# A change to a kernel

A Trainium2 kernel in Tile for eight cores. Each change is traced through the code before it is run; then its result is given, and at the end why.

## The inputs

From the reference program:

~~~python
kernel_name = 'mk_adj_ffn_d2_adj_r2_d42aa0'
~~~

The reference program's inputs, by name, type and shape, before any split over the cores:

~~~text
x: bfloat16 [8192, 128]
adj: bfloat16 [8192, 8192]
L0_gnn_weight: bfloat16 [257, 128]
L0_gnn_bias: bfloat16 [128]
L0_ffn_router_w: bfloat16 [8, 128]
L0_ffn_w1: bfloat16 [8, 128, 128]
L0_ffn_b1: bfloat16 [8, 128]
L0_ffn_w2: bfloat16 [8, 128, 128]
L0_ffn_b2: bfloat16 [8, 128]
L1_gnn_weight: bfloat16 [128, 128]
L1_gnn_bias: bfloat16 [128]
L1_ffn_Wg: bfloat16 [128, 8]
L1_ffn_bg: bfloat16 [8]
L1_ffn_bias: bfloat16 [8]
L1_ffn_W1: bfloat16 [8, 128, 256]
L1_ffn_b1: bfloat16 [8, 256]
L1_ffn_W2: bfloat16 [8, 256, 128]
L1_ffn_b2: bfloat16 [8, 128]
~~~

## The kernel

This version passes the check below.

~~~python
import contextlib
import concourse.bass as bass
import concourse.tile as tile
from concourse import mybir
from concourse import replica_groups as rg
from concourse.masks import make_identity
BF = mybir.dt.bfloat16
F32 = mybir.dt.float32
U32 = mybir.dt.uint32
ACT = mybir.ActivationFunctionType
ALU = mybir.AluOpType
AX = mybir.AxisListType
GROUP = [list(range(8))]
POOL = [mybir.EngineType.Pool]
def input_shard_spec():
    return {}
def _send(cc, arm, dst, out_ap, in_ap, sem):
    i = rg.get_cc_xor_peer_info(arm.logical, (arm.logical ^ dst) & 7, node_id_4=arm.node_id_4)
    far = rg.dma_engine_bitmask_d2d()
    cc.remote_dma(out_ap, in_ap, remote_sem=sem, pid=i.peer_pid, routing_id=i.peer_routing_id,
                  dma_engine_mask=(i.peer_dma_mask & ~far) or i.peer_dma_mask)
def kernel(tc, ins, outs):
    nc = tc.nc
    A, x, out = ins["adj"], ins["x"], outs[0]
    V, S, G, PE, SP = nc.vector, nc.scalar, nc.gpsimd, nc.tensor, nc.sync
    def mm(o, l, r, start, stop):
        PE.matmul(o, lhsT=l, rhs=r, start=start, stop=stop, skip_group_check=True)
    pid = SP.partition_id()
    rows = [SP.snap(((pid + d) % 8) * 1024) for d in range(5)]
    with (
        tc.sbuf_pool(name="per", bufs=1) as per,
        tc.sbuf_pool(name="wk", bufs=2) as wk,
        tc.psum_pool(name="ps", bufs=1) as pp,
    ):
        BANKS = {"tp": 3, "jb": 2, "ac": 2, "ep": 1}
        def bank(tag):
            return pp.tile([128, 512], F32, name="b" + tag, tag=tag, bufs=BANKS[tag])
        def ptile(shape, dt, name, tag=None, bufs=1):
            return per.tile(shape, dt, name=name, tag=tag or name, bufs=bufs)
        def tok(q):
            return slice(128 * q, 128 * q + 128)
        ring = ptile([128, 9, 2048], BF, "ring")
        def block_src(r, c):
            return A[bass.ds(rows[r], 1024), bass.ds(rows[c], 1024)]
        def load_block(r, c, where):
            src = block_src(r, c).rearrange("(p c t) i -> c p t i", c=4, t=2)
            if isinstance(where, str):
                whole = ptile([128, 4, 2, 1024], BF, f"n{r}{c}{where}", where)
                tiles = [whole[:, k] for k in range(4)]
            else:
                tiles = [ring[:, k, :].rearrange("p (t i) -> p t i", t=2) for k in where]
            for k in range(4):
                SP.dma_start(out=tiles[k], in_=src[k])
            return tiles
        def load_z(r, c, where):
            if isinstance(where, str):
                z = ptile([128, 32, 256], BF, f"z{r}{c}", where)[:]
            else:
                z = ring[:, where : where + 4, :].rearrange("p k (a w) -> p (k a) w", w=256)
            for b in range(4):
                SP.dma_start(out=z[32 * b : 32 * b + 32], in_=block_src(r, c).rearrange("(r a) (b w) -> b r a w", a=32, b=4)[b])
            return z
        def load_x(d, name):
            t = ptile([128, 8, 128], BF, f"x{d}", name)
            SP.dma_start(
                out=t[:].rearrange("p q d -> p (q d)"),
                in_=x[bass.ds(rows[d], 1024), :].rearrange("(p q) d -> p (q d)", q=8),
            )
            return t
        taken = [0]
        def late4(name, shape, dt):
            t = ring[:, taken[0], :]
            taken[0] += 1
            if dt == F32:
                t = t.bitcast(F32)
            if len(shape) == 3:
                return t.rearrange("p (a b) -> p a b", b=shape[2])
            return t.rearrange("p (a b c) -> p a b c", b=shape[2], c=shape[3])
        idf = ptile([128, 128], F32, "idf")
        make_identity(nc, idf[:])
        mhalf = ptile([128, 8], F32, "mhalf")
        G.memset(mhalf[:], -0.5)
        idb = ptile([128, 128], BF, "idb")
        zb = ptile([128, 128], BF, "zb")
        V.memset(zb[:], 0.0)
        ones = ptile([128, 1], BF, "ones")
        V.memset(ones[:], 1.0)
        x0 = load_x(0, "x0")
        nat = {"II": load_block(0, 0, "TIJ4")}
        z1 = load_z(0, 1, 0)
        nat["JI1"] = load_block(1, 0, "TIJ3")
        z2 = load_z(0, 2, 4)
        gw = ins["L0_gnn_weight"]
        wab = ptile([128, 2, 128], BF, "wab")
        S.dma_start(out=wab[:], in_=gw[0:256, :].rearrange("(k p) d -> p k d", k=2))
        wlast = ptile([128, 2, 128], BF, "wlast")
        S.dma_start(out=wlast[:, 0], in_=gw[127, :].partition_broadcast(128))
        S.dma_start(out=wlast[:, 1], in_=gw[255, :].partition_broadcast(128))
        w256 = ptile([128, 128], BF, "w256")
        S.dma_start(out=w256[:], in_=gw[256, :].partition_broadcast(128))
        G.tensor_tensor(out=wab[:], in0=wab[:], in1=wlast[:], op=ALU.subtract)
        S.dma_start(out=wab[127:128, 0, :], in_=ins["L0_gnn_bias"][:].unsqueeze(0))
        wx, wn = wab[:, 0], wab[:, 1]
        small = ptile([128, 128], BF, "small")
        G.memset(small[:], 0.0)
        S.dma_start(out=small[0:8, :], in_=ins["L0_ffn_router_w"][:, :])
        S.dma_start(out=small[8:16, :], in_=ins["L0_ffn_b1"][:, :])
        m0b2 = ptile([128, 128], BF, "m0b2")
        G.memset(m0b2[:], 0.0)
        S.dma_start(out=m0b2[0:8, :], in_=ins["L0_ffn_b2"][:, :])
        m1b2 = ptile([128, 128], BF, "m1b2")
        G.memset(m1b2[:], 0.0)
        S.dma_start(out=m1b2[0:8, :], in_=ins["L1_ffn_b2"][:, :])
        e_ps = bank("ep")
        for _ in range(30):
            mm(e_ps[:, 0:128], zb[:], zb[:], True, True)
        V.tensor_copy(out=idb[:], in_=idf[:])
        def ln_rstd(src, q0, n, name):
            def t(k):
                return wk.tile([128, 8], F32, name=name + k, tag="ln" + k)[:, 0:n]
            st = wk.tile([128, 8, 6], F32, name=name + "st", tag="lnst")
            for q in range(n):
                V.bn_stats(st[:, q, :], src[:, q0 + q, :])
            sm, dm, cv, rs = t("sm"), t("dm"), t("cv"), t("rs")
            V.tensor_tensor(out=dm, in0=st[:, 0:n, 1], in1=st[:, 0:n, 4], op=ALU.subtract)
            V.tensor_tensor(out=cv, in0=st[:, 0:n, 2], in1=st[:, 0:n, 5], op=ALU.add)
            V.tensor_scalar(out=cv, in0=cv, scalar1=1.0 / 128, scalar2=1e-5, op0=ALU.mult, op1=ALU.add)
            V.scalar_tensor_tensor(out=dm, in0=dm, scalar=0.25, in1=dm, op0=ALU.mult, op1=ALU.mult)
            V.tensor_tensor(out=cv, in0=cv, in1=dm, op=ALU.add)
            G.tensor_tensor(out=rs, in0=cv, in1=mhalf[:, 0:n], op=ALU.pow)
            V.tensor_tensor(out=sm, in0=st[:, 0:n, 1], in1=st[:, 0:n, 4], op=ALU.add)
            return sm, rs
        def ln_apply(E, src, dst, q0, n, sm, rs, name, cols=128, s0=None, act=()):
            s0 = q0 if s0 is None else s0
            nm = wk.tile([128, 8], F32, name=name + "nm", tag="lnnm")[:, 0:n]
            E.tensor_tensor(out=nm, in0=sm, in1=rs, op=ALU.mult)
            E.tensor_scalar(out=nm, in0=nm, scalar1=-0.5, scalar2=None, op0=ALU.mult)
            for q in range(n):
                if q in act:
                    S.activation(dst[:, q0 + q, 0:cols], src[:, s0 + q, 0:cols], ACT.Identity, bias=nm[:, q : q + 1], scale=rs[:, q : q + 1])
                    continue
                E.tensor_scalar(out=dst[:, q0 + q, 0:cols], in0=src[:, s0 + q, 0:cols], scalar1=rs[:, q : q + 1], scalar2=nm[:, q : q + 1], op0=ALU.mult, op1=ALU.add)
        xn0 = ptile([128, 8, 128], BF, "xn0")
        G.memset(xn0[:, :, 127:128], 1.0)
        sm, rs = ln_rstd(x0, 0, 8, "l0")
        ln_apply(V, x0, xn0, 0, 8, sm, rs, "l0", 127)
        def spread(dsts, src, name):
            with tc.collective(replica_groups=GROUP, shared_outs=dsts, sems=4, stream=name) as cc:
                for arm in tc.SwitchCoreId(POOL, n=128):
                    for d in (1, 2, 3, 4):
                        _send(cc, arm, (arm.logical - d) % 8, dsts[d - 1], src, cc.sems[d - 1])
                for d in (1, 2, 3, 4):
                    cc.wait_inc(cc.sems[d - 1], 8, acquire=[dsts[d - 1]])
        def flat(t):
            return t.rearrange("p q d -> p (q d)")
        xg = [ptile([128, 8, 128], BF, f"xg{d}") for d in (1, 2, 3, 4)]
        spread([flat(t[:]) for t in xg], flat(xn0[:]), "xn")
        xn = [xn0] + xg
        T = {}
        def tr_unit(b, ci, h):
            if b not in T:
                T[b] = ptile([128, 4, 1024, 2], BF, "T" + b)
            ps = bank("tp")
            for cc in range(2):
                for t in range(2):
                    PE.matmul(
                        ps[:, 256 * cc + 128 * t : 256 * cc + 128 * t + 128],
                        lhsT=nat[b][2 * h + cc][:, t, :].bitcast(F32)[:, ci::4],
                        rhs=idf[:], is_transpose=True, start=True, stop=True, skip_group_check=True,
                    )
            S.copy(out=T[b][:, ci, 512 * h : 512 * h + 512, :].rearrange("p m t -> p (m t)").bitcast(F32), in_=ps[:])
        def tr_list(b, h_outer):
            idx = [(ci, h) for h in range(2) for ci in range(4)] if h_outer else [(ci, h) for ci in range(4) for h in range(2)]
            return [lambda ci=ci, h=h: tr_unit(b, ci, h) for ci, h in idx]
        def tr_dve(b, z):
            T[b] = ptile([128, 4, 1024, 2], BF, "T" + b)
            zu = z.rearrange("p a w -> p (a w)").bitcast(U32).rearrange("p (k q s c) -> p k q s c", k=4, q=8, c=4)
            for c in range(4):
                to = T[b][:, c].rearrange("p m t -> p (m t)").bitcast(U32).rearrange("p (q r k) -> p k q r", q=8, k=4)
                V.transpose(to, zu[:, :, :, :, c])
        def spmm_list(dst, b, feat, first, last, halves=(0, 1), h_outer=False, qs=range(8)):
            idx = [(h, q) for h in halves for q in qs] if h_outer else [(h, q) for q in qs for h in halves]
            def one(h, q):
                return lambda: mm(dst[h][:], feat[:, q, :], T[b][:, q // 2, 512 * h : 512 * h + 512, q % 2], first and q == 0, last and q == 7)
            return [one(h, q) for h, q in idx]
        mm(e_ps[:, 0:16], zb[:, 0:128], zb[:, 0:16], True, False)
        def edge(b, nj, q, accum, engine, groups=(0, 1)):
            c, t = q // 2, q % 2
            P = wk.tile([128, 8, 128], BF, name="P", tag="P", bufs=6)
            sl = slice(4 * groups[0], 4 * groups[-1] + 4)
            po = P[:, sl, :]
            a0 = T[b][:, c, :, t].rearrange("p (q k) -> p q k", q=8)[:, sl, :]
            a1 = nj[c][:, t, :].rearrange("p (k q) -> p q k", q=8)[:, sl, :]
            if engine is G:
                G.tensor_tensor(out=po, in0=a0, in1=a1, op=ALU.mult)
                if accum is not None:
                    S.activation(po, po, ACT.Copy, accum_out=accum[:, q : q + 1])
            else:
                kw = {"accum_out": accum[:, q : q + 1]} if accum is not None else {}
                V.scalar_tensor_tensor(out=po, in0=a0, scalar=1.0, in1=a1, op0=ALU.mult, op1=ALU.mult, **kw)
            def sums():
                for qi in range(sl.start, sl.stop):
                    mm(e_ps[:, qi : qi + 1], P[:, qi, :], ones[:], False, False)
            return sums
        def edges(b, d, pool, ahead=6, groups=(0, 1)):
            accum = msgs[d][:, 512:520] if 0 < d < 4 else None
            nj = nat[f"JI{d}" if d else "II"]
            sums = []
            def issue(q):
                sums.append(edge(b, nj, q, accum, G if q in pool else V, groups))
            def item(q):
                def f():
                    sums[q]()
                    if q + ahead < 8:
                        issue(q + ahead)
                return f
            for q in range(ahead):
                issue(q)
            return [item(q) for q in range(8)]
        acc = [bank("ac"), bank("ac")]
        msgs = {d: ptile([128, 520], F32, f"msg{d}", "msg", 3) for d in (1, 2, 3)}
        def j_list(d):
            jp = [bank("jb"), bank("jb")]
            return jp, spmm_list(jp, f"JI{d}", xn0, True, True)
        def finish_j(d, jp):
            for h in range(2):
                S.copy(out=msgs[d][:, 256 * h : 256 * h + 256].bitcast(BF), in_=jp[h][:])
        def exchange(dst, src, d, name):
            with tc.collective(replica_groups=GROUP, shared_outs=[dst], sems=1, stream=name) as cc:
                for arm in tc.SwitchCoreId(POOL, n=128):
                    _send(cc, arm, (arm.logical + d) % 8, dst, src, cc.sems[0])
                cc.wait_inc(cc.sems[0], 8, acquire=[dst])
        recv = [ptile([128, 520], F32, f"recv0{d}", f"recv{d}") for d in (1, 2, 3)]
        def weave(*lists):
            n = max(len(l) for l in lists)
            for k in range(n):
                for l in lists:
                    for f in l[k * len(l) // n : (k + 1) * len(l) // n]:
                        f()
        def lag(n, items):
            return [lambda: None] * n + items
        fixed = contextlib.ExitStack()
        fixed.enter_context(tc.manual_schedule(engines={mybir.EngineType.PE, mybir.EngineType.DVE, mybir.EngineType.Pool, mybir.EngineType.SP}))
        weave(tr_list("II", True))
        weave(spmm_list(acc, "II", xn0, True, False), edges("II", 0, (1, 3, 5)))
        tr_dve("IJ1", z1)
        nat["JI2"] = load_block(2, 0, (0, 1, 2, 3))
        xnT = ptile([128, 1024], BF, "xnT")
        tps = bank("tp")
        for q in range(8):
            PE.transpose(tps[:].bitcast(BF)[:, q * 128 : q * 128 + 128], xn0[:, q, :], idb[:])
        S.copy(out=xnT[:], in_=tps[:].bitcast(BF))
        tps = bank("tp")
        PE.transpose(tps[:].bitcast(BF)[:, 0:128], small[:], idb[:])
        routerT = ptile([128, 8], BF, "routerT")
        b1T = ptile([128, 8], F32, "b1T")
        V.tensor_copy(out=routerT[:], in_=tps[:].bitcast(BF)[:, 0:8])
        V.tensor_copy(out=b1T[:], in_=tps[:].bitcast(BF)[:, 8:16])
        weave(tr_list("JI1", True))
        jp, jl = j_list(1)
        weave(jl + spmm_list(acc, "IJ1", xn[1], False, False), lag(1, edges("IJ1", 1, (2, 5))))
        finish_j(1, jp)
        exchange(recv[0][:], msgs[1][:], 1, "x01")
        z3 = load_z(0, 3, "TIJ4")
        tr_dve("IJ2", z2)
        nat["JI3"] = load_block(3, 0, (4, 5, 6, 7))
        weave(tr_list("JI2", True), spmm_list(acc, "IJ2", xn[2], False, False))
        jp, jl = j_list(2)
        weave(jl, lag(1, edges("IJ2", 2, (2, 5))))
        finish_j(2, jp)
        exchange(recv[1][:], msgs[2][:], 2, "x02")
        tr_dve("IJ3", z3)
        z4 = load_z(0, 4, 0)
        weave(tr_list("JI3", True), spmm_list(acc, "IJ3", xn[3], False, False))
        jp, jl = j_list(3)
        weave(jl, lag(1, edges("IJ3", 3, (2, 5))))
        finish_j(3, jp)
        exchange(recv[2][:], msgs[3][:], 3, "x03")
        nat["JI4"] = load_block(4, 0, (8, 4, 5, 6))
        tr_dve("IJ4", z4)
        m0w1 = ptile([128, 8, 128], BF, "m0w1", "xg1")
        SP.dma_start(out=m0w1[:], in_=ins["L0_ffn_w1"][:, :, :].rearrange("e d f -> d e f"))
        m0w2 = ptile([128, 8, 128], BF, "m0w2", "xg2")
        SP.dma_start(out=m0w2[:], in_=ins["L0_ffn_w2"][:, :, :].rearrange("e d f -> d e f"))
        def bcast(src, n, name):
            t = ptile([128, n], BF, name)
            SP.dma_start(out=t[:], in_=src.partition_broadcast(128))
            return t
        g1w = ptile([128, 128], BF, "g1w")
        SP.dma_start(out=g1w[:], in_=ins["L1_gnn_weight"][:, :])
        g1b = bcast(ins["L1_gnn_bias"][:], 128, "g1b")
        wgs = ptile([128, 2, 8], BF, "wgs")
        SP.dma_start(out=wgs[:, 0], in_=ins["L1_ffn_Wg"][:, :])
        SP.dma_start(out=wgs[:, 1], in_=ins["L1_ffn_Wg"][127, :].partition_broadcast(128))
        wg = ptile([128, 8], BF, "wg")
        bgs = ptile([128, 2, 8], BF, "bgs")
        SP.dma_start(out=bgs[:, 0], in_=ins["L1_ffn_bg"][:].partition_broadcast(128))
        SP.dma_start(out=bgs[:, 1], in_=ins["L1_ffn_bias"][:].partition_broadcast(128))
        bg = ptile([128, 8], F32, "bg")
        nn = late4("nn", [128, 2, 8, 128], BF)
        sf = late4("sf", [128, 2, 8, 128], BF)
        cmb = late4("cmb", [128, 2, 8, 128], BF)
        x2 = late4("x2", [128, 8, 128], F32)
        m1w1 = late4("m1w1", [128, 8, 256], BF)
        m1w2 = late4("m1w2", [128, 8, 2, 128], BF)
        srecv = [late4(f"srecv{k}", [128, 2, 1024], BF) for k in range(2)]
        cb0 = [ring[:, k : k + 2, :].rearrange("p k (a b) -> p (k a) b", b=512) for k in (7, 4)]
        nT = nn[:, 1].rearrange("p a b -> p (a b)")
        cT = cmb[:, 1].rearrange("p a b -> p (a b)")
        s0, fin = sf[:, 0], sf[:, 1]
        x1 = [ptile([128, 4, 128], F32, f"x1{g}", f"xg{3 + g}") for g in range(2)]
        def transpose4(src, dst, q0, tag="ep"):
            ps = bank(tag)
            pb = ps[:].bitcast(BF)
            for k in range(4):
                PE.transpose(pb[:, k * 128 : k * 128 + 128], src[:, q0 + k, :], idb[:])
            S.copy(out=dst[:, q0 * 128 : q0 * 128 + 512], in_=pb[:, 0:512])
        def top2(lg, g, floor):
            def t(n, shape=(128, 4, 8)):
                return wk.tile(list(shape), F32, name="t2" + n, tag="t2" + n, bufs=2)
            m1, m2, k1, p, den = t("m1", (128, 4)), t("m2", (128, 4)), t("k1"), t("p"), t("dn")
            bc = lambda a: a[:].unsqueeze(2).broadcast_to([128, 4, 8])
            V.tensor_reduce(out=m1[:], in_=lg, axis=AX.X, op=ALU.max)
            V.tensor_tensor(out=p[:], in0=lg, in1=bc(m1), op=ALU.subtract)
            S.activation(den[:], p[:], ACT.Tanh, scale=0.5)
            V.scalar_tensor_tensor(out=k1[:], in0=p[:], scalar=0.0, in1=lg, op0=ALU.is_ge, op1=ALU.bypass)
            V.scalar_tensor_tensor(out=k1[:], in0=k1[:], scalar=-3.0e38, in1=p[:], op0=ALU.mult, op1=ALU.add)
            V.tensor_reduce(out=m2[:], in_=k1[:], axis=AX.X, op=ALU.max)
            V.tensor_tensor(out=k1[:], in0=p[:], in1=bc(m2), op=ALU.is_ge)
            yield
            V.tensor_scalar(out=p[:], in0=den[:], scalar1=-1.0, scalar2=1.0, op0=ALU.mult, op1=ALU.add)
            V.reciprocal(out=p[:], in_=p[:])
            V.scalar_tensor_tensor(out=p[:], in0=den[:], scalar=1.0, in1=p[:], op0=ALU.add, op1=ALU.mult)
            if floor:
                V.tensor_reduce(out=m2[:], in_=p[:], axis=AX.X, op=ALU.add)
            V.tensor_tensor(out=p[:], in0=p[:], in1=k1[:], op=ALU.mult)
            V.tensor_reduce(out=m1[:], in_=p[:], axis=AX.X, op=ALU.add)
            if floor:
                V.scalar_tensor_tensor(out=m1[:], in0=m2[:], scalar=1e-12, in1=m1[:], op0=ALU.mult, op1=ALU.max)
            V.reciprocal(out=m1[:], in_=m1[:])
            V.tensor_tensor(out=cmb[:, 0, 4 * g : 4 * g + 4, 0:8], in0=p[:], in1=bc(m1), op=ALU.mult)
            yield
        def combine_rows(g, b2, y, cb, first=0):
            transpose4(cmb[:, 0], cT, 4 * g, "tp")
            for e in range(first, 8):
                SP.dma_start(out=cb[:, e, :], in_=cT[e : e + 1, 512 * g : 512 * g + 512].unsqueeze(1).broadcast_to([1, 128, 512]))
            for k in range(4):
                mm(y[:, k * 128 : k * 128 + 128], cT[:, (4 * g + k) * 128 : (4 * g + k) * 128 + 128], b2[:], k == 0, False)
        nbT = ptile([128, 1024], BF, "nbT", "msg", 3)
        e = ptile([128, 8], F32, "e")
        dinv = ptile([128, 8], F32, "dinv")
        y0 = {}
        pre = {}
        NB = 3
        def chain0_pre(g):
            pre[g] = bank("tp")
            for k in range(4):
                q = 4 * g + k
                o = pre[g][:, k * 128 : k * 128 + 128]
                mm(o, xnT[:, q * 128 : q * 128 + 128], wx, k == 0, False)
                mm(o, idb[:], x0[:, q, :], False, False)
                for d in range(2):
                    mm(o, recv[d][:, 0:512].bitcast(BF)[:, tok(q)], wn, False, False)
        def chain0(g):
            qs = range(4 * g, 4 * g + 4)
            ps = pre[g]
            S.copy(out=nbT[:, 512 * g : 512 * g + 512], in_=acc[g][:])
            for k, q in enumerate(qs):
                mm(ps[:, k * 128 : k * 128 + 128], recv[2][:, 0:512].bitcast(BF)[:, tok(q)], wn, False, False)
            yield
            for k, q in enumerate(qs):
                mm(ps[:, k * 128 : k * 128 + 128], nbT[:, tok(q)], wn, False, True)
            yield
            sl = slice(4 * g, 4 * g + 4)
            V.tensor_tensor(out=e[:, sl], in0=e_ps[:, sl], in1=er[:, sl], op=ALU.add)
            for k, q in enumerate(qs):
                V.scalar_tensor_tensor(out=x1[g][:, k, :], in0=w256[:], scalar=e[:, q : q + 1], in1=ps[:, k * 128 : k * 128 + 128], op0=ALU.mult, op1=ALU.add)
            sm, rs = ln_rstd(x1[g], 0, 4, f"l1{g}")
            yield
            ln_apply(V, x1[g], nn[:, 0], 4 * g, 4, sm, rs, f"l1{g}", s0=0, act=(1, 3))
            yield
            transpose4(nn[:, 0], nT, 4 * g, "tp")
            yield
            lg = bank("tp")
            for k, q in enumerate(qs):
                mm(lg[:, k * 8 : k * 8 + 8], nT[:, q * 128 : q * 128 + 128], routerT[:], True, True)
            yield
            yield from top2(lg[:, 0:32].rearrange("p (a b) -> p a b", b=8), g, True)
            y0[g] = bank("ac")
            combine_rows(g, m0b2, y0[g], cb0[g], NB)
            yield
            for k, q in enumerate(qs):
                mm(e_ps[:, 8 + q : 9 + q], nbT[:, tok(q)], idb[:, 127:128], False, False)
                for d in range(3):
                    mm(e_ps[:, 8 + q : 9 + q], recv[d][:, 0:512].bitcast(BF)[:, tok(q)], idb[:, 127:128], False, False)
            V.tensor_scalar(out=dinv[:, sl], in0=e_ps[:, 8 + 4 * g : 12 + 4 * g], scalar1=1.0, scalar2=None, op0=ALU.add)
            G.tensor_tensor(out=dinv[:, sl], in0=dinv[:, sl], in1=mhalf[:, 0:4], op=ALU.pow)
            G.tensor_tensor(out=x1[g][:], in0=x1[g][:], in1=nn[:, 0, sl, :], op=ALU.add)
        def drain(gen, n=None):
            k = 0
            for _ in gen:
                k += 1
                if n and k >= n:
                    return True
            return False
        chain0_pre(0)
        chain0_pre(1)
        weave(spmm_list(acc, "IJ4", xn[4], False, True, halves=(0,)), lag(1, edges("IJ4", 4, (2, 5), groups=(0,))))
        er = ptile([128, 8], F32, "er")
        V.tensor_tensor(out=er[:], in0=recv[0][:, 512:520], in1=recv[1][:, 512:520], op=ALU.add)
        V.tensor_tensor(out=er[:], in0=er[:], in1=recv[2][:, 512:520], op=ALU.add)
        G.memset(cmb, 0.0)
        c0, c1 = chain0(0), chain0(1)
        hold = {}
        def moe0_a(i):
            g, e_ = i // 8, i % 8
            hp = bank("jb")
            mm(hp[:], m0w1[:, e_, :], nT[:, 512 * g : 512 * g + 512], True, True)
            if i % 2 == 0:
                hold[i] = hc = wk.tile([128, 1024], BF, name="hc", tag="P", bufs=6)
                hold[i + 1] = hc[:, 512:1024]
                hold[i] = hc[:, 0:512]
            S.activation(hold[i], hp[:], ACT.Gelu, bias=b1T[:, e_ : e_ + 1])
        def moe0_b(i):
            g, e_ = i // 8, i % 8
            if e_ < NB:
                cb = bank("tp")
                for k in range(4):
                    mm(cb[:, k * 128 : k * 128 + 128], cmb[:, 0, 4 * g + k, e_ : e_ + 1].broadcast_to([128, 128]), idb[:], True, True)
                V.tensor_tensor(out=hold[i], in0=hold[i], in1=cb[:], op=ALU.mult)
                return
            V.tensor_tensor(out=hold[i], in0=hold[i], in1=cb0[g][:, e_, :], op=ALU.mult)
        def moe0_c(i):
            g, e_ = i // 8, i % 8
            hc = hold.pop(i)
            for k in range(4):
                mm(y0[g][:, k * 128 : k * 128 + 128], hc[:, k * 128 : k * 128 + 128], m0w2[:, e_, :], False, e_ == 7)
        def chain1(g):
            sl = slice(4 * g, 4 * g + 4)
            V.tensor_tensor(out=x2[:, sl, :], in0=x1[g][:], in1=y0[g][:].rearrange("p (k d) -> p k d", d=128), op=ALU.add)
            sm, rs = ln_rstd(x2, 4 * g, 4, f"l2{g}")
            yield
            V.tensor_tensor(out=rs, in0=rs, in1=dinv[:, sl], op=ALU.mult)
            ln_apply(V, x2, nn[:, 0], 4 * g, 4, sm, rs, f"l2{g}")
            yield
            transpose4(nn[:, 0], nT, 4 * g, "ep")
            yield
            ps = bank("ep")
            for k in range(4):
                q = 4 * g + k
                mm(ps[:, k * 128 : k * 128 + 128], nT[:, q * 128 : q * 128 + 128], g1w[:], True, True)
            S.copy(out=s0[:, sl, :].rearrange("p a b -> p (a b)"), in_=ps[:])
            yield
        d0, d1 = chain1(0), chain1(1)
        def run(fs):
            for f in fs:
                f()
        last = edges("IJ4", 4, (2, 5), 3, groups=(1,))
        m4 = spmm_list(acc, "IJ4", xn[4], False, True, halves=(1,))
        run(m4[:2])
        drain(c0, 1)
        run(m4[2:4])
        drain(c0, 1)
        run(m4[4:])
        drain(c1, 1)
        drain(c0, 1)
        run(last[:3])
        drain(c0, 2)
        run(last[3:5])
        drain(c0, 1)
        moe0_a(0)
        run(last[5:])
        drain(c1, 2)
        moe0_a(1)
        drain(c0, 1)
        drain(c1, 1)
        drain(c0, 1)
        drain(c1, 1)
        drain(c0, 1)
        for i in range(2, 6):
            moe0_a(i)
        drain(c1, 2)
        moe0_b(0)
        moe0_a(6)
        drain(c1, 1)
        moe0_b(1)
        moe0_a(7)
        drain(c1, 1)
        moe0_b(2)
        for i in range(3):
            moe0_c(i)
        drain(c0)
        drain(c1)
        for i in range(3, 17):
            if i + 5 < 16:
                moe0_a(i + 5)
            if i < 16:
                moe0_b(i)
            if i > 3:
                moe0_c(i - 1)
            if i >= 9 and i % 2 == 1:
                drain(d0, 1)
        drain(d0)
        fixed.close()
        G.tensor_tensor(out=wg[:], in0=wgs[:, 0], in1=wgs[:, 1], op=ALU.subtract)
        G.tensor_tensor(out=bg[:], in0=bgs[:, 0], in1=bgs[:, 1], op=ALU.add)
        jps = {1: [bank("jb"), bank("jb")], 2: [bank("tp"), bank("tp")]}
        early = spmm_list(jps[1], "JI1", s0, True, True, qs=range(4)) + spmm_list(jps[2], "JI2", s0, True, True, qs=range(4))
        for k in range(4):
            drain(d1, 1)
            for f in early[4 * k : 4 * k + 4]:
                f()
        drain(d1)
        s0f = s0.rearrange("p a b -> p (a b)")
        srv = [srecv[d // 2][:, d % 2, :] for d in range(4)]
        spread(srv, s0f, "s")
        SP.dma_start(out=m1w1, in_=ins["L1_ffn_W1"][:, :, :].rearrange("e d f -> d e f"))
        for k in range(2):
            m1r = wk.tile([128, 4, 256], BF, name="m1r", tag="P", bufs=6)
            SP.dma_start(out=m1r[:], in_=ins["L1_ffn_W1"][4 * k : 4 * k + 4, 127, :].partition_broadcast(128))
            G.tensor_tensor(out=m1w1[:, 4 * k : 4 * k + 4, :], in0=m1w1[:, 4 * k : 4 * k + 4, :], in1=m1r[:], op=ALU.subtract)
        SP.dma_start(out=m1w1[127:128, :, :], in_=ins["L1_ffn_b1"][:, :].unsqueeze(0))
        SP.dma_start(
            out=m1w2.rearrange("p e k d -> p (e k) d"),
            in_=ins["L1_ffn_W2"][:, :, :].rearrange("e (k f) d -> f (e k) d", k=2),
        )
        recv1 = [ptile([128, 1024], BF, f"recv1{d}", f"recv{d}") for d in (1, 2, 3)]
        for d in (1, 2, 3):
            if d == 3:
                jps[3] = [bank("jb"), bank("jb")]
            for f in spmm_list(jps[d], f"JI{d}", s0, d == 3, True, qs=range(4, 8) if d < 3 else range(8)):
                f()
            msg = ptile([128, 1024], BF, f"msg1{d}", "msg", 3)
            for h in range(2):
                (S.copy if h else V.tensor_copy)(out=msg[:, 512 * h : 512 * h + 512], in_=jps[d][h][:])
            exchange(recv1[d - 1][:], msg[:], d, f"x1{d}")
        G.tensor_tensor(out=x2, in0=x2, in1=g1b[:].unsqueeze(1).broadcast_to([128, 8, 128]), op=ALU.add)
        acc1 = [bank("ac"), bank("ac")]
        feats = [s0] + [t.rearrange("p (a b) -> p a b", b=128) for t in srv]
        main1 = []
        for h in range(2):
            part = []
            for d in range(5):
                part += spmm_list(acc1, "II" if d == 0 else f"IJ{d}", feats[d], d == 0, d == 4, halves=(h,))
            main1.append(part)
        zT = wk.tile([128, 1024], BF, name="zT", tag="P", bufs=6)
        big = [ptile([128, 2, 4096], BF, f"big{g}", f"TJI{1 + g}") for g in range(2)]
        cb1 = [t[:, 1, :].rearrange("p (a b) -> p a b", b=512) for t in big]
        lands = [t[:, 0, 0:3584].rearrange("p (a b) -> p a b", b=512) for t in big]
        for t in lands:
            G.memset(t, 0.0)
        x3 = x1
        y1 = {}
        G.memset(nn[:, 0, :, 127:128], 1.0)
        def chain2(g):
            qs = range(4 * g, 4 * g + 4)
            S.copy(out=zT[:, 512 * g : 512 * g + 512], in_=acc1[g][:])
            ps = bank("tp")
            for k, q in enumerate(qs):
                o = ps[:, k * 128 : k * 128 + 128]
                mm(o, idb[:], s0[:, q, :], k == 0, False)
                for d in range(3):
                    mm(o, recv1[d][:, tok(q)], idb[:], False, False)
            yield
            for k, q in enumerate(qs):
                mm(ps[:, k * 128 : k * 128 + 128], zT[:, tok(q)], idb[:], False, True)
            yield
            for k, q in enumerate(qs):
                V.scalar_tensor_tensor(out=x3[g][:, k, :], in0=ps[:, k * 128 : k * 128 + 128], scalar=dinv[:, q : q + 1], in1=x2[:, q, :], op0=ALU.mult, op1=ALU.add)
            sm, rs = ln_rstd(x3[g], 0, 4, f"l3{g}")
            yield
            ln_apply(V, x3[g], nn[:, 0], 4 * g, 4, sm, rs, f"l3{g}", 127, s0=0)
            yield
            transpose4(nn[:, 0], nT, 4 * g, "tp")
            yield
            lp = bank("ep")
            for k, q in enumerate(qs):
                mm(lp[:, k * 8 : k * 8 + 8], nT[:, q * 128 : q * 128 + 128], wg[:], True, True)
            lg = wk.tile([128, 4, 8], F32, name="lg", tag="lg")
            V.tensor_tensor(out=lg[:], in0=lp[:, 0:32].rearrange("p (a b) -> p a b", b=8), in1=bg[:].unsqueeze(1).broadcast_to([128, 4, 8]), op=ALU.add)
            yield
            yield from top2(lg[:], g, False)
            y1[g] = bank("ac")
            combine_rows(g, m1b2, y1[g], cb1[g])
            yield
        for f in main1[0]:
            f()
        z0, z1 = chain2(0), chain2(1)
        for k in range(10):
            drain(z0, 1)
            for f in main1[1][4 * k : 4 * k + 4]:
                f()
        drain(z0)
        xes = ptile([128, 4, 512], BF, "xes", "TJI3")
        def moe1_a(i):
            g, e_ = i // 8, i % 8
            xe = xes[:, i % 4]
            V.tensor_tensor(out=xe, in0=nT[:, 512 * g : 512 * g + 512], in1=cb1[g][:, e_, :], op=ALU.mult)
            hold[i] = xe
        def moe1_b(i):
            e_ = i % 8
            xe = hold.pop(i)
            hc = wk.tile([128, 1024], BF, name="hc1", tag="P", bufs=6)
            for k in range(2):
                hp = bank("tp" if k else "jb")
                mm(hp[:], m1w1[:, e_, 128 * k : 128 * k + 128], xe, True, True)
                if k == 0 or i % 2:
                    S.activation(hc[:, 512 * k : 512 * k + 512], hp[:], ACT.Relu)
                else:
                    V.tensor_scalar_max(out=hc[:, 512 * k : 512 * k + 512], in0=hp[:], scalar1=0.0)
            hold[i] = hc
        def moe1_c(i):
            g, e_ = i // 8, i % 8
            hc = hold.pop(i)
            for k in range(2):
                for j in range(4):
                    mm(y1[g][:, j * 128 : j * 128 + 128], hc[:, 512 * k + 128 * j : 512 * k + 128 * j + 128], m1w2[:, e_, k, :], False, e_ == 7 and k == 1)
        def gather(g):
            sl = slice(4 * g, 4 * g + 4)
            V.tensor_tensor(out=fin[:, sl, :], in0=x3[g][:], in1=y1[g][:].rearrange("p (k d) -> p k d", d=128), op=ALU.add)
            land = lands[g]
            with tc.collective(replica_groups=GROUP, shared_outs=[land], sems=1, stream=f"fin{g}") as cc:
                for arm in tc.SwitchCoreId(POOL, n=128):
                    r = arm.logical % 8
                    if r:
                        _send(cc, arm, 0, land[:, r - 1, :], flat(fin[:, sl, :]), cc.sems[0])
                    else:
                        cc.wait_entry_barrier(synchronizes=[land])
                        cc.wait_inc(cc.sems[0], 7 * 8, acquire=[land])
            ov = out[:, :].rearrange("(r p q) d -> p r (q d)", r=8, q=8)[:, :, 512 * g : 512 * g + 512]
            SP.dma_start(out=ov[:, 0, :], in_=flat(fin[:, sl, :]))
            SP.dma_start(out=ov[:, 1:8, :], in_=land)
        for i in range(19):
            if i == 7:
                drain(z1)
            if i < 16:
                moe1_a(i)
            if 1 <= i < 17:
                moe1_b(i - 1)
            if 3 <= i:
                moe1_c(i - 3)
            if i < 7:
                drain(z1, 2)
            if i == 11:
                gather(0)
        gather(1)
~~~

## The check

Each version is built for the chip and then run in the instruction-level simulator with its race detector on. The run must end, and the outputs must be finite and agree with the reference within bounds. A version can fail by a data race, a semaphore race, a deadlock, NaN or inf, wrong values, a read of memory that it has not written, or a refusal by the build. The simulator fills memory that was never written with NaN and refuses most reads of bytes that still belong to an earlier tile. Tile gives a tile its slot at its first write; tiles of one tag take their slots in the order in which the code first writes them, while other ready work may be reordered; a deadlock over slots is found when the kernel is built.

## Change 1, to the kernel above

~~~diff
--- before.py
+++ after.py
@@ -106,44 +106,51 @@
         S.dma_start(out=small[0:8, :], in_=ins["L0_ffn_router_w"][:, :])
         S.dma_start(out=small[8:16, :], in_=ins["L0_ffn_b1"][:, :])
         m0b2 = ptile([128, 128], BF, "m0b2")
-        G.memset(m0b2[:], 0.0)
         S.dma_start(out=m0b2[0:8, :], in_=ins["L0_ffn_b2"][:, :])
         m1b2 = ptile([128, 128], BF, "m1b2")
-        G.memset(m1b2[:], 0.0)
         S.dma_start(out=m1b2[0:8, :], in_=ins["L1_ffn_b2"][:, :])
         e_ps = bank("ep")
         for _ in range(30):
             mm(e_ps[:, 0:128], zb[:], zb[:], True, True)
         V.tensor_copy(out=idb[:], in_=idf[:])
-        def ln_rstd(src, q0, n, name):
-            def t(k):
-                return wk.tile([128, 8], F32, name=name + k, tag="ln" + k)[:, 0:n]
+        def ln_stats(src, q0, n, name):
             st = wk.tile([128, 8, 6], F32, name=name + "st", tag="lnst")
+            mv = wk.tile([128, 8, 2], F32, name=name + "mv", tag="lnmv")
+            rs = wk.tile([128, 8], F32, name=name + "rs", tag="lnrs")[:, 0:n]
             for q in range(n):
                 V.bn_stats(st[:, q, :], src[:, q0 + q, :])
-            sm, dm, cv, rs = t("sm"), t("dm"), t("cv"), t("rs")
-            V.tensor_tensor(out=dm, in0=st[:, 0:n, 1], in1=st[:, 0:n, 4], op=ALU.subtract)
-            V.tensor_tensor(out=cv, in0=st[:, 0:n, 2], in1=st[:, 0:n, 5], op=ALU.add)
-            V.tensor_scalar(out=cv, in0=cv, scalar1=1.0 / 128, scalar2=1e-5, op0=ALU.mult, op1=ALU.add)
-            V.scalar_tensor_tensor(out=dm, in0=dm, scalar=0.25, in1=dm, op0=ALU.mult, op1=ALU.mult)
-            V.tensor_tensor(out=cv, in0=cv, in1=dm, op=ALU.add)
-            G.tensor_tensor(out=rs, in0=cv, in1=mhalf[:, 0:n], op=ALU.pow)
-            V.tensor_tensor(out=sm, in0=st[:, 0:n, 1], in1=st[:, 0:n, 4], op=ALU.add)
-            return sm, rs
-        def ln_apply(E, src, dst, q0, n, sm, rs, name, cols=128, s0=None, act=()):
+                yield
+            for q in range(n):
+                V.bn_aggr(mv[:, q, :], st[:, q, :])
+                yield
+            V.tensor_scalar(out=rs, in0=mv[:, 0:n, 1], scalar1=1e-5, scalar2=None, op0=ALU.add)
+            G.tensor_tensor(out=rs, in0=rs, in1=mhalf[:, 0:n], op=ALU.pow)
+            return mv[:, 0:n, 0], rs
+        def ln_apply(src, dst, q0, n, mean, rs, cols=128, s0=None):
             s0 = q0 if s0 is None else s0
-            nm = wk.tile([128, 8], F32, name=name + "nm", tag="lnnm")[:, 0:n]
-            E.tensor_tensor(out=nm, in0=sm, in1=rs, op=ALU.mult)
-            E.tensor_scalar(out=nm, in0=nm, scalar1=-0.5, scalar2=None, op0=ALU.mult)
             for q in range(n):
-                if q in act:
-                    S.activation(dst[:, q0 + q, 0:cols], src[:, s0 + q, 0:cols], ACT.Identity, bias=nm[:, q : q + 1], scale=rs[:, q : q + 1])
-                    continue
-                E.tensor_scalar(out=dst[:, q0 + q, 0:cols], in0=src[:, s0 + q, 0:cols], scalar1=rs[:, q : q + 1], scalar2=nm[:, q : q + 1], op0=ALU.mult, op1=ALU.add)
+                V.tensor_scalar(out=dst[:, q0 + q, 0:cols], in0=src[:, s0 + q, 0:cols], scalar1=mean[:, q : q + 1], scalar2=rs[:, q : q + 1], op0=ALU.subtract, op1=ALU.mult)
+                yield
+        def drain(gen, n=None):
+            k = 0
+            for v in gen:
+                k += v is True
+                if n and k >= n:
+                    return
+        def mix(*pairs):
+            left = [[g, n] for g, n in pairs]
+            while left:
+                for p in list(left):
+                    v = next(p[0], StopIteration)
+                    p[1] -= v is True
+                    if v is StopIteration or not p[1]:
+                        left.remove(p)
         xn0 = ptile([128, 8, 128], BF, "xn0")
         G.memset(xn0[:, :, 127:128], 1.0)
-        sm, rs = ln_rstd(x0, 0, 8, "l0")
-        ln_apply(V, x0, xn0, 0, 8, sm, rs, "l0", 127)
+        def norm0():
+            mean, rs = yield from ln_stats(x0, 0, 8, "l0")
+            yield from ln_apply(x0, xn0, 0, 8, mean, rs, 127)
+        drain(norm0())
         def spread(dsts, src, name):
             with tc.collective(replica_groups=GROUP, shared_outs=dsts, sems=4, stream=name) as cc:
                 for arm in tc.SwitchCoreId(POOL, n=128):
@@ -318,34 +325,47 @@
         def top2(lg, g, floor):
             def t(n, shape=(128, 4, 8)):
                 return wk.tile(list(shape), F32, name="t2" + n, tag="t2" + n, bufs=2)
-            m1, m2, k1, p, den = t("m1", (128, 4)), t("m2", (128, 4)), t("k1"), t("p"), t("dn")
-            bc = lambda a: a[:].unsqueeze(2).broadcast_to([128, 4, 8])
-            V.tensor_reduce(out=m1[:], in_=lg, axis=AX.X, op=ALU.max)
-            V.tensor_tensor(out=p[:], in0=lg, in1=bc(m1), op=ALU.subtract)
-            S.activation(den[:], p[:], ACT.Tanh, scale=0.5)
-            V.scalar_tensor_tensor(out=k1[:], in0=p[:], scalar=0.0, in1=lg, op0=ALU.is_ge, op1=ALU.bypass)
-            V.scalar_tensor_tensor(out=k1[:], in0=k1[:], scalar=-3.0e38, in1=p[:], op0=ALU.mult, op1=ALU.add)
-            V.tensor_reduce(out=m2[:], in_=k1[:], axis=AX.X, op=ALU.max)
-            V.tensor_tensor(out=k1[:], in0=p[:], in1=bc(m2), op=ALU.is_ge)
-            yield
-            V.tensor_scalar(out=p[:], in0=den[:], scalar1=-1.0, scalar2=1.0, op0=ALU.mult, op1=ALU.add)
+            mx, k1, p, th = t("mx"), t("k1"), t("p"), t("th")
+            m1, m2 = t("m1", (128, 4)), t("m2", (128, 4))
+            bc = lambda a: a.broadcast_to([128, 4, 8])
+            for k in range(4):
+                V.max(out=mx[:, k, :], in_=lg[:, k, :])
+                yield
+            V.tensor_tensor(out=p[:], in0=lg, in1=bc(mx[:, :, 0:1]), op=ALU.subtract)
+            S.activation(th[:], p[:], ACT.Tanh, scale=0.5)
+            yield
+            V.tensor_tensor(out=k1[:], in0=lg, in1=bc(mx[:, :, 1:2]), op=ALU.is_ge)
+            yield
+            V.tensor_scalar(out=p[:], in0=th[:], scalar1=-1.0, scalar2=1.0, op0=ALU.mult, op1=ALU.add)
+            yield
             V.reciprocal(out=p[:], in_=p[:])
-            V.scalar_tensor_tensor(out=p[:], in0=den[:], scalar=1.0, in1=p[:], op0=ALU.add, op1=ALU.mult)
+            yield
+            V.scalar_tensor_tensor(out=p[:], in0=th[:], scalar=1.0, in1=p[:], op0=ALU.add, op1=ALU.mult)
+            yield
             if floor:
                 V.tensor_reduce(out=m2[:], in_=p[:], axis=AX.X, op=ALU.add)
+                yield
             V.tensor_tensor(out=p[:], in0=p[:], in1=k1[:], op=ALU.mult)
+            yield
             V.tensor_reduce(out=m1[:], in_=p[:], axis=AX.X, op=ALU.add)
+            yield
             if floor:
                 V.scalar_tensor_tensor(out=m1[:], in0=m2[:], scalar=1e-12, in1=m1[:], op0=ALU.mult, op1=ALU.max)
+                yield
             V.reciprocal(out=m1[:], in_=m1[:])
-            V.tensor_tensor(out=cmb[:, 0, 4 * g : 4 * g + 4, 0:8], in0=p[:], in1=bc(m1), op=ALU.mult)
-            yield
+            yield
+            V.tensor_tensor(out=cmb[:, 0, 4 * g : 4 * g + 4, 0:8], in0=p[:], in1=bc(m1[:].unsqueeze(2)), op=ALU.mult)
+            yield True
         def combine_rows(g, b2, y, cb, first=0):
-            transpose4(cmb[:, 0], cT, 4 * g, "tp")
+            pb = bank("tp")[:].bitcast(BF)
+            for k in range(4):
+                PE.transpose(pb[0:8, k * 128 : k * 128 + 128], cmb[:, 0, 4 * g + k, 0:8], idb[:])
+            ct = cT[0:8, 512 * g : 512 * g + 512]
+            S.copy(out=ct, in_=pb[0:8, 0:512])
             for e in range(first, 8):
                 SP.dma_start(out=cb[:, e, :], in_=cT[e : e + 1, 512 * g : 512 * g + 512].unsqueeze(1).broadcast_to([1, 128, 512]))
             for k in range(4):
-                mm(y[:, k * 128 : k * 128 + 128], cT[:, (4 * g + k) * 128 : (4 * g + k) * 128 + 128], b2[:], k == 0, False)
+                mm(y[:, k * 128 : k * 128 + 128], ct[:, k * 128 : k * 128 + 128], b2[0:8, :], k == 0, False)
         nbT = ptile([128, 1024], BF, "nbT", "msg", 3)
         e = ptile([128, 8], F32, "e")
         dinv = ptile([128, 8], F32, "dinv")
@@ -367,28 +387,30 @@
             S.copy(out=nbT[:, 512 * g : 512 * g + 512], in_=acc[g][:])
             for k, q in enumerate(qs):
                 mm(ps[:, k * 128 : k * 128 + 128], recv[2][:, 0:512].bitcast(BF)[:, tok(q)], wn, False, False)
-            yield
+            yield True
             for k, q in enumerate(qs):
                 mm(ps[:, k * 128 : k * 128 + 128], nbT[:, tok(q)], wn, False, True)
-            yield
+            yield True
             sl = slice(4 * g, 4 * g + 4)
             V.tensor_tensor(out=e[:, sl], in0=e_ps[:, sl], in1=er[:, sl], op=ALU.add)
+            yield
             for k, q in enumerate(qs):
                 V.scalar_tensor_tensor(out=x1[g][:, k, :], in0=w256[:], scalar=e[:, q : q + 1], in1=ps[:, k * 128 : k * 128 + 128], op0=ALU.mult, op1=ALU.add)
-            sm, rs = ln_rstd(x1[g], 0, 4, f"l1{g}")
-            yield
-            ln_apply(V, x1[g], nn[:, 0], 4 * g, 4, sm, rs, f"l1{g}", s0=0, act=(1, 3))
-            yield
+                yield
+            mean, rs = yield from ln_stats(x1[g], 0, 4, f"l1{g}")
+            yield True
+            yield from ln_apply(x1[g], nn[:, 0], 4 * g, 4, mean, rs, s0=0)
+            yield True
             transpose4(nn[:, 0], nT, 4 * g, "tp")
-            yield
+            yield True
             lg = bank("tp")
             for k, q in enumerate(qs):
                 mm(lg[:, k * 8 : k * 8 + 8], nT[:, q * 128 : q * 128 + 128], routerT[:], True, True)
-            yield
+            yield True
             yield from top2(lg[:, 0:32].rearrange("p (a b) -> p a b", b=8), g, True)
             y0[g] = bank("ac")
             combine_rows(g, m0b2, y0[g], cb0[g], NB)
-            yield
+            yield True
             for k, q in enumerate(qs):
                 mm(e_ps[:, 8 + q : 9 + q], nbT[:, tok(q)], idb[:, 127:128], False, False)
                 for d in range(3):
@@ -396,20 +418,12 @@
             V.tensor_scalar(out=dinv[:, sl], in0=e_ps[:, 8 + 4 * g : 12 + 4 * g], scalar1=1.0, scalar2=None, op0=ALU.add)
             G.tensor_tensor(out=dinv[:, sl], in0=dinv[:, sl], in1=mhalf[:, 0:4], op=ALU.pow)
             G.tensor_tensor(out=x1[g][:], in0=x1[g][:], in1=nn[:, 0, sl, :], op=ALU.add)
-        def drain(gen, n=None):
-            k = 0
-            for _ in gen:
-                k += 1
-                if n and k >= n:
-                    return True
-            return False
         chain0_pre(0)
         chain0_pre(1)
         weave(spmm_list(acc, "IJ4", xn[4], False, True, halves=(0,)), lag(1, edges("IJ4", 4, (2, 5), groups=(0,))))
         er = ptile([128, 8], F32, "er")
         V.tensor_tensor(out=er[:], in0=recv[0][:, 512:520], in1=recv[1][:, 512:520], op=ALU.add)
         V.tensor_tensor(out=er[:], in0=er[:], in1=recv[2][:, 512:520], op=ALU.add)
-        G.memset(cmb, 0.0)
         c0, c1 = chain0(0), chain0(1)
         hold = {}
         def moe0_a(i):
@@ -438,24 +452,25 @@
         def chain1(g):
             sl = slice(4 * g, 4 * g + 4)
             V.tensor_tensor(out=x2[:, sl, :], in0=x1[g][:], in1=y0[g][:].rearrange("p (k d) -> p k d", d=128), op=ALU.add)
-            sm, rs = ln_rstd(x2, 4 * g, 4, f"l2{g}")
-            yield
+            yield
+            mean, rs = yield from ln_stats(x2, 4 * g, 4, f"l2{g}")
+            yield True
             V.tensor_tensor(out=rs, in0=rs, in1=dinv[:, sl], op=ALU.mult)
-            ln_apply(V, x2, nn[:, 0], 4 * g, 4, sm, rs, f"l2{g}")
-            yield
+            yield from ln_apply(x2, nn[:, 0], 4 * g, 4, mean, rs)
+            yield True
             transpose4(nn[:, 0], nT, 4 * g, "ep")
-            yield
+            yield True
             ps = bank("ep")
             for k in range(4):
                 q = 4 * g + k
                 mm(ps[:, k * 128 : k * 128 + 128], nT[:, q * 128 : q * 128 + 128], g1w[:], True, True)
             S.copy(out=s0[:, sl, :].rearrange("p a b -> p (a b)"), in_=ps[:])
-            yield
+            yield True
         d0, d1 = chain1(0), chain1(1)
         def run(fs):
             for f in fs:
                 f()
-        last = edges("IJ4", 4, (2, 5), 3, groups=(1,))
+        last = edges("IJ4", 4, (2, 3), 4, groups=(1,))
         m4 = spmm_list(acc, "IJ4", xn[4], False, True, halves=(1,))
         run(m4[:2])
         drain(c0, 1)
@@ -464,29 +479,28 @@
         run(m4[4:])
         drain(c1, 1)
         drain(c0, 1)
-        run(last[:3])
-        drain(c0, 2)
-        run(last[3:5])
+        run(last[:2])
         drain(c0, 1)
-        moe0_a(0)
-        run(last[5:])
-        drain(c1, 2)
-        moe0_a(1)
+        run(last[2:4])
         drain(c0, 1)
+        run(last[4:])
         drain(c1, 1)
         drain(c0, 1)
+        for i in range(4):
+            moe0_a(i)
+        mix((c1, 2), (c0, 1))
+        drain(c1, 2)
+        drain(c0, 1)
+        moe0_a(4)
+        moe0_a(5)
+        def units(*idx):
+            for i in idx:
+                moe0_b(i)
+                yield
+        mix((c1, 1), (units(0, 1, 2), 1))
         drain(c1, 1)
-        drain(c0, 1)
-        for i in range(2, 6):
-            moe0_a(i)
-        drain(c1, 2)
-        moe0_b(0)
         moe0_a(6)
-        drain(c1, 1)
-        moe0_b(1)
         moe0_a(7)
-        drain(c1, 1)
-        moe0_b(2)
         for i in range(3):
             moe0_c(i)
         drain(c0)
@@ -495,10 +509,13 @@
             if i + 5 < 16:
                 moe0_a(i + 5)
             if i < 16:
-                moe0_b(i)
+                if i in (10, 12):
+                    mix((d0, 1), (units(i, i + 1), 1))
+                elif i not in (11, 13):
+                    moe0_b(i)
             if i > 3:
                 moe0_c(i - 1)
-            if i >= 9 and i % 2 == 1:
+            if i in (14, 15):
                 drain(d0, 1)
         drain(d0)
         fixed.close()
@@ -561,28 +578,29 @@
                 mm(o, idb[:], s0[:, q, :], k == 0, False)
                 for d in range(3):
                     mm(o, recv1[d][:, tok(q)], idb[:], False, False)
-            yield
+            yield True
             for k, q in enumerate(qs):
                 mm(ps[:, k * 128 : k * 128 + 128], zT[:, tok(q)], idb[:], False, True)
-            yield
+            yield True
             for k, q in enumerate(qs):
                 V.scalar_tensor_tensor(out=x3[g][:, k, :], in0=ps[:, k * 128 : k * 128 + 128], scalar=dinv[:, q : q + 1], in1=x2[:, q, :], op0=ALU.mult, op1=ALU.add)
-            sm, rs = ln_rstd(x3[g], 0, 4, f"l3{g}")
-            yield
-            ln_apply(V, x3[g], nn[:, 0], 4 * g, 4, sm, rs, f"l3{g}", 127, s0=0)
-            yield
+                yield
+            mean, rs = yield from ln_stats(x3[g], 0, 4, f"l3{g}")
+            yield True
+            yield from ln_apply(x3[g], nn[:, 0], 4 * g, 4, mean, rs, 127, s0=0)
+            yield True
             transpose4(nn[:, 0], nT, 4 * g, "tp")
-            yield
+            yield True
             lp = bank("ep")
             for k, q in enumerate(qs):
                 mm(lp[:, k * 8 : k * 8 + 8], nT[:, q * 128 : q * 128 + 128], wg[:], True, True)
-            lg = wk.tile([128, 4, 8], F32, name="lg", tag="lg")
+            lg = wk.tile([128, 4, 8], F32, name="lg", tag="lg", bufs=1)
             V.tensor_tensor(out=lg[:], in0=lp[:, 0:32].rearrange("p (a b) -> p a b", b=8), in1=bg[:].unsqueeze(1).broadcast_to([128, 4, 8]), op=ALU.add)
-            yield
+            yield True
             yield from top2(lg[:], g, False)
             y1[g] = bank("ac")
             combine_rows(g, m1b2, y1[g], cb1[g])
-            yield
+            yield True
         for f in main1[0]:
             f()
         z0, z1 = chain2(0), chain2(1)
~~~

### Trace

1. Hunks in diff order.
 - The `G.memset` of `m0b2` and `m1b2` is dropped; rows 8:128 stay unwritten.
 - `ln_rstd` becomes the generator `ln_stats` (`bn_aggr`, tags `lnst`, `lnmv`, `lnrs`); `ln_apply` uses subtract then mult; new `drain`, `mix`, `norm0`.
 - `top2` uses `V.max` into `t2mx`; `t2dn` becomes `t2th`.
 - `combine_rows` transposes only 8 columns and contracts over 8 rows.
 - `chain0`, `chain1` and `chain2` gain bare yields, with `yield True` as the counted points; the old `drain` and `G.memset(cmb, 0.0)` go.
 - `last` uses pool (2,3) and ahead 4; the drain schedule is rewritten around `mix` and `units`.
 - The moe0 loop moves `d0`; the `lg` tag gets `bufs=1`.

2. Do any reads still touch the unwritten rows of `m0b2` or `m1b2`? Their only reader is `mm(y[...], ct[...], b2[0:8, :], k == 0, False)`. Rows 0:8 come from `S.dma_start(out=m0b2[0:8, :], ...)` and its `m1b2` twin. The contraction covers 8 partitions on both operands, so rows 8:128 never enter.

3. Without its memset, `cmb` (ring slot 2) holds leftovers of `z4`. Readers: `cmb[:, 0, 4 * g + k, 0:8]` in the transpose and `cmb[:, 0, 4 * g + k, e_ : e_ + 1]` with `e_ < NB` = 3. Writer: `top2`'s last line, columns 0:8 of rows 4g..4g+3. `cT` is `cmb[:, 1]`; `ct = cT[0:8, 512*g : ...]` is written by `S.copy`, and the DMAs read rows e = 3..7 (layer 0) or 0..7 (layer 1). All are inside 0:8. Columns 8:128 have no reader left.

4. Shapes in `combine_rows`. `PE.transpose(pb[0:8, k*128 : ...], cmb[:, 0, q, 0:8], idb[:])` has input [128,8] and output [8,128]. The bf16 runs have even length (128) and start at 256 B multiples, so the paired 2-byte write that the Trainium skill's PSUM page describes puts each element at its own address. `S.copy` reads exactly `pb[0:8, 0:512]`, all of it written. The y matmul has K=8, M=128 and N=128; `start` is only at k=0, whose clear covers the bank in all four quadrants, and k=1..3 overwrite clear bits. Later `moe0_c` accumulates with start False over those columns. All four K=8 matmuls start at partition 0, so no two different row positions write the bank.

5. Arithmetic of the norm. The old code read mean pairs at 1 and 4 and summed squares at 2 and 5; `bn_aggr` of the same six words gives mean and variance. rs = (var+1e-5)^-0.5, then (x-mean)*rs. For `chain1`, rs is multiplied by dinv before the apply, as before, which scales the whole term. Both pointer scalars are F32. The G pow is in place on SBUF. `mean` and `rs` arrive by `yield from` with a return value, so the tuple unpacks.

6. `top2` values. `V.max` takes eight elements and gives eight in descending order, so column 0 is the max and column 1 the second. `p = lg - max`; th = tanh(p/2); (1+th)/(1-th) = exp(p). `k1 = lg >= second` keeps two. Exact ties at the top would differ from the old selection only in degenerate data. Each instruction has one PSUM input (`lg`) beside SBUF `mx`. With floor False, `m2` is never written, and since slots come at first write it takes none.

7. Does the counting still line up? `k += v is True` counts only marked yields. `chain0` marks: Y1 recv, Y2 nbT, Y3 stats, Y4 apply, Y5 transpose, Y6 lg, Y7 top2, Y8 combine. Hand run: c0 Y1, c0 Y2, all of m4, c1 Y1, c0 Y3; `last[:2]`, c0 Y4; `last[2:4]`, c0 Y5; `last[4:]`, c1 Y2, c0 Y6; moe0_a 0..3 (nT group 0 ready from Y5). `mix((c1, 2), (c0, 1))` gives c1 Y3, Y4 and c0 Y7; then c1 Y5, Y6; c0 Y8; moe0_a 4,5; `mix` gives c1 Y7 with units 0,1,2 (cmb group 0 ready); c1 Y8. Both chains then drain to the end.

8. `mix` ends? `next(p[0], StopIteration)` returns the class on exhaustion; `v is True` is then False and the removal fires. `units` yields None and leaves by exhaustion. c0 leaves at its first True and stays suspended, its name keeping it alive.

9. Edge sums. c0 Y3 reads `e_ps[:, 0:4]`, completed by the groups=(0,) weave. c1 Y3 reads 4:8 after `run(last[4:])` has issued all eight sums. For `last`, q=0..3 are issued up front, item q issues q+4, and `sums[q]` exists each time (item 3 issues 7). At most four or five P tiles live out of 6.

10. PSUM tag `tp`, three slots, in first-write order: pre0, pre1, c0's transpose, c0's lg, c1's transpose, c1's lg, c0's combine, cb for units 0..2, c1's combine. c0's lg enters after pre0's last read (Y3). At c1's transpose, pre1 was read out in c1 Y3 and lg0 by `k1` in the mix, both earlier in order. During the units only lg1 stays live beside one or two cb banks. No write needs a slot whose last reader comes later.

11. Could the wk tags with two slots lock? `lnst`, `lnmv`, `lnrs`: l10 and l11 overlap, and l20 starts at i=10 of the moe loop, after both applies. `t2` tiles: c0 then c1, then z0 then z1, each after the one two before has finished. `lg` with one slot: z1 begins only after `drain(z0)`, whose `k1` is lg's last read. The `hc` tile for i=12 follows `moe0_c(1)`.

12. The moe0 loop. At i=10, d0 reads `y0[0]`; its last matmul `moe0_c(7)` was issued at i=8. `units(10, 11)` needs moe0_a(11), issued at i=6; `units(12, 13)` needs moe0_a(13), issued at i=8. i=11 and 13 skip b; `moe0_c(11)` runs at i=12, after b(11). d0's apply at i=12 overwrites nn group 0 after c0's final add; its transpose at i=14 overwrites nT group 0 long after moe0_a(7). d0 marks Y1..Y4 at 10, 12, 14, 15. The `ep` bank is free of `e_ps` by then, since both dinv reads precede the loop.

13. Layer 1: z0 has eight marks against ten drains; extra drains do nothing. z1 takes two per trip: Y8 at i=3, end at i=4, before moe1_a(8). `y1[1]` takes the slot of `acc1[1]`, read at z1 Y1.

14. Space per partition in wk: removed `lnsm`, `lndm`, `lncv`, `lnnm` 4×64 = 256 B and one `lg` buffer 128 B; added `lnmv` 128 B and `t2mx` 256 B. Net change 384 − 384 = 0 bytes.

15. Weighing: no fault was found. The riskiest new access is reading `cmb` and `b2` without zero fill, closed by the `0:8` slices in `combine_rows` and by `top2` writing columns 0:8 first. The next is the interleaved use of `tp`, closed in step 10. The forecast is that the version passes, with a small residue for operand rules of `V.max` and `bn_aggr` in the builder.

Verdict before the run: it passes the check (chance of passing: 88 in 100).

### Result

The version passed the check.

## Why change 1 passed

A near version was refused by the build:

~~~text
ValueError: Not enough space for pool "wk" with 13.9375 kb per partition, max_allocated=0 in MemoryType.SB. There was 13.8125 kb per partition left
Pool allocated at kernel.py:45
~~~

From that version to this one:

~~~diff
--- before.py
+++ after.py
@@ -339,5 +339,7 @@
             V.tensor_scalar(out=p[:], in0=th[:], scalar1=-1.0, scalar2=1.0, op0=ALU.mult, op1=ALU.add)
             yield
-            V.scalar_tensor_tensor(out=p[:], in0=th[:], scalar=1.0, in1=p[:], op0=ALU.add, op1=ALU.divide)
+            V.reciprocal(out=p[:], in_=p[:])
+            yield
+            V.scalar_tensor_tensor(out=p[:], in0=th[:], scalar=1.0, in1=p[:], op0=ALU.add, op1=ALU.mult)
             yield
             if floor:
@@ -351,5 +353,7 @@
                 V.scalar_tensor_tensor(out=m1[:], in0=m2[:], scalar=1e-12, in1=m1[:], op0=ALU.mult, op1=ALU.max)
                 yield
-            V.tensor_tensor(out=cmb[:, 0, 4 * g : 4 * g + 4, 0:8], in0=p[:], in1=bc(m1[:].unsqueeze(2)), op=ALU.divide)
+            V.reciprocal(out=m1[:], in_=m1[:])
+            yield
+            V.tensor_tensor(out=cmb[:, 0, 4 * g : 4 * g + 4, 0:8], in0=p[:], in1=bc(m1[:].unsqueeze(2)), op=ALU.mult)
             yield True
         def combine_rows(g, b2, y, cb, first=0):
@@ -591,5 +595,5 @@
             for k, q in enumerate(qs):
                 mm(lp[:, k * 8 : k * 8 + 8], nT[:, q * 128 : q * 128 + 128], wg[:], True, True)
-            lg = wk.tile([128, 4, 8], F32, name="lg", tag="lg")
+            lg = wk.tile([128, 4, 8], F32, name="lg", tag="lg", bufs=1)
             V.tensor_tensor(out=lg[:], in0=lp[:, 0:32].rearrange("p (a b) -> p a b", b=8), in1=bg[:].unsqueeze(1).broadcast_to([128, 4, 8]), op=ALU.add)
             yield True
~~~

The tightest place is SBUF space in pool `wk`, and `lg = wk.tile([128, 4, 8], F32, name="lg", tag="lg", bufs=1)` keeps it legal.

The near version differs in this line only by lacking `bufs=1`, so `lg` takes the pool's `bufs=2`. One `[4, 8]` F32 tile is 4 × 8 × 4 = 128 B per partition. The message asks 13.9375 KiB (14272 B) where 13.8125 KiB (14144 B) are left: short by 128 B, one `lg` buffer.

The tags agree, with the 16 B `t2m1` and `t2m2` tiles padded to 32 B:
- `P` 6 × 2048 = 12288
- `lnst` 384
- `lnmv` 128
- `lnrs` 64
- `t2mx`, `t2k1`, `t2p`, `t2th` 1024
- `t2m1`, `t2m2` 128
- `lg` 128

The sum is 14144 B, so nothing is spare. The old kernel also needed 14144 B.

One slot is enough: the last read of `lg` is the `k1` comparison in `top2`, and `drain(z0)` finishes it before `z1` begins.

The deciding rule, that a pool's reservation must fit what is left, comes from the message. The two `ALU.divide` lines are not named by it; their effect was not run.

On a chip. No chip run of this version is shown, and a pass in the simulator leaves that open.

The trace in hindsight. The forecast was right. Step 14 decided it on space: 4×64 + 128 = 384 B leave, and 128 + 256 = 384 B come, so `wk` stays at the passing kernel's size. It formed no total, so it did not show that the fit is exact. Step 11 closed the single `lg` slot.

Step 11 is false in "`l10` and `l11` overlap": c0 passes its apply mark (Y4) after `run(last[:2])`, before c1 reaches its stats in `mix((c1, 2), (c0, 1))`. The remaining counts hold.

The pass settles the doubt in step 15 about whether the builder takes `V.max` and `bn_aggr`, and the removed zero fills in the simulator.

To carry over. When a change to a nearly full pool swaps tags, add every tag's padded size times its `bufs` in bytes; where one tag is cut to a single buffer to pay for it, check that the earlier tile's last read precedes the next tile's first write.
